# Per-tile scale table for the dense and expert MLP phase: its row layout, its per-slot copy and the scratch for the routed output scale

A Trainium2 kernel in raw Bass, reviewed for correctness before it was run.

## The reference

~~~python
import numpy as np
import jax
import jax.numpy as jnp
def _softmax(x, axis=-1):
    return jax.nn.softmax(x, axis=axis)
def _gelu(x):
    return jax.nn.gelu(x, approximate=True)
def _silu(x):
    return jax.nn.silu(x)
def _sigmoid(x):
    return jax.nn.sigmoid(x)
def _layernorm(x, axis=-1, eps=1e-05):
    m = jnp.mean(x, axis=axis, keepdims=True)
    v = jnp.var(x, axis=axis, keepdims=True)
    return (x - m) / jnp.sqrt(v + eps)
def _scatter_add(tgt, idx, src, axis=0):
    return tgt.at[idx].add(src)
def _segment_sum(src, seg, n):
    return jax.ops.segment_sum(src, seg, n)
kernel_name = 'mk_prb_d1_jaxref_r4_5c1961'
def setup_inputs(seed: int=0):
    np.random.seed(seed)
    _w = jnp.asarray
    def _L0_attn_setup():
        import jax, jax.numpy as jnp
        import numpy as np
        EPS = 1e-06
        CHUNK = 64
        GATE_LOGIT_NORMALIZER = 16.0
        NUM_HEADS = 4
        def _rms(x, w):
            return x * jax.lax.rsqrt(jnp.mean(x * x, axis=-1, keepdims=True) + EPS) * w
        def _gla_chunk(q, k, v, glog, num_heads):
            B, T, Dk = q.shape
            Dv = v.shape[-1]
            dk, dv = (Dk // num_heads, Dv // num_heads)
            Nc = T // CHUNK
            def split(x, d):
                return x.reshape(B, T, num_heads, d).transpose(0, 2, 1, 3).reshape(B, num_heads, Nc, CHUNK, d)
            q, k, v, g = (split(q, dk), split(k, dk), split(v, dv), split(glog, dk))
            b = jnp.cumsum(g, axis=3)
            scale = dk ** (-0.5)
            qe = q * jnp.exp(b) * scale
            mask = jnp.tril(jnp.ones((CHUNK, CHUNK), dtype=bool))
            A = jnp.einsum('bhncd,bhnsd->bhncs', qe, k * jnp.exp(-b))
            A = jnp.where(mask, A, 0.0)
            o_intra = jnp.einsum('bhncs,bhnsd->bhncd', A, v)
            def step(S, xs):
                qe_c, k_c, v_c, b_c = xs
                blast = b_c[:, :, -1, :]
                o_inter = jnp.einsum('bhcd,bhde->bhce', qe_c, S)
                kd = k_c * jnp.exp(blast[:, :, None, :] - b_c)
                S_new = S * jnp.exp(blast)[..., None] + jnp.einsum('bhcd,bhce->bhde', kd, v_c)
                return (S_new, o_inter)
            S0 = jnp.zeros((B, num_heads, dk, dv), q.dtype)
            xs = tuple((jnp.moveaxis(t, 2, 0) for t in (qe, k, v, b)))
            _, o_inter = jax.lax.scan(step, S0, xs)
            o = o_intra + jnp.moveaxis(o_inter, 0, 2)
            return o.reshape(B, num_heads, T, dv).transpose(0, 2, 1, 3)
        key = jax.random.key(seed)
        ks = jax.random.split(key, 12)
        B, T, Hs = (4, 512, 256)
        Dk, Dv, I, R = (128, 256, 704, 16)
        p = lambda k, s: jax.random.normal(k, s, jnp.float32) * 0.02
        return {'hidden_states': jax.random.normal(ks[0], (B, T, Hs), jnp.float32), 'attn_norm_w': jnp.ones((Hs,), jnp.float32), 'Wq': p(ks[1], (Hs, Dk)), 'Wk': p(ks[2], (Hs, Dk)), 'Wv': p(ks[3], (Hs, Dv)), 'Wg': p(ks[4], (Hs, Dv)), 'Wgk1': p(ks[5], (Hs, R)), 'Wgk2': p(ks[6], (R, Dk)), 'bgk2': jnp.zeros((Dk,), jnp.float32), 'gnorm_w': jnp.ones((Dv // NUM_HEADS,), jnp.float32), 'Wo': p(ks[7], (Dv, Hs)), 'mlp_norm_w': jnp.ones((Hs,), jnp.float32), 'W_gate': p(ks[8], (Hs, I)), 'W_up': p(ks[9], (Hs, I)), 'W_down': p(ks[10], (I, Hs))}
    _L0_attn_in = _L0_attn_setup()
    def _L0_ffn_setup():
        import jax, jax.numpy as jnp
        import numpy as np
        EPS = 1e-06
        TOP_K = 2
        def rms_norm(x, scale, eps=EPS):
            xf = x.astype(jnp.float32)
            mean_sq = jnp.mean(xf * xf, axis=-1, keepdims=True)
            return (xf * (scale.astype(jnp.float32) * jax.lax.rsqrt(mean_sq + eps))).astype(x.dtype)
        key = jax.random.key(seed)
        k0, k1, k2, k3 = jax.random.split(key, 4)
        B, S, D, H, E = (2, 512, 256, 704, 8)
        x = jax.random.normal(k0, (B, S, D), dtype=jnp.float32)
        norm_scale = jnp.ones((D,), dtype=jnp.float32)
        w_router = jax.random.normal(k1, (E, D), dtype=jnp.float32) * 0.02
        w_up = jax.random.normal(k2, (E, 2 * H, D), dtype=jnp.float32) * 0.02
        w_down = jax.random.normal(k3, (E, D, H), dtype=jnp.float32) * 0.02
        return {'x': x, 'norm_scale': norm_scale, 'w_router': w_router, 'w_up': w_up, 'w_down': w_down}
    _L0_ffn_in = _L0_ffn_setup()
    _d = {'L0_attn_hidden_states': _L0_attn_in['hidden_states'], 'L0_attn_attn_norm_w': _L0_attn_in['attn_norm_w'], 'L0_attn_Wq': _L0_attn_in['Wq'], 'L0_attn_Wk': _L0_attn_in['Wk'], 'L0_attn_Wv': _L0_attn_in['Wv'], 'L0_attn_Wg': _L0_attn_in['Wg'], 'L0_attn_Wgk1': _L0_attn_in['Wgk1'], 'L0_attn_Wgk2': _L0_attn_in['Wgk2'], 'L0_attn_bgk2': _L0_attn_in['bgk2'], 'L0_attn_gnorm_w': _L0_attn_in['gnorm_w'], 'L0_attn_Wo': _L0_attn_in['Wo'], 'L0_attn_mlp_norm_w': _L0_attn_in['mlp_norm_w'], 'L0_attn_W_gate': _L0_attn_in['W_gate'], 'L0_attn_W_up': _L0_attn_in['W_up'], 'L0_attn_W_down': _L0_attn_in['W_down'], 'L0_ffn_norm_scale': _L0_ffn_in['norm_scale'], 'L0_ffn_w_router': _L0_ffn_in['w_router'], 'L0_ffn_w_up': _L0_ffn_in['w_up'], 'L0_ffn_w_down': _L0_ffn_in['w_down']}
    _x0 = _d['L0_attn_hidden_states']
    _d['L0_attn_hidden_states'] = jax.random.normal(jax.random.fold_in(jax.random.key(seed), 1), (4, 1024, 256), dtype=_x0.dtype)
    del _x0
    return _d
def reference(L0_attn_hidden_states, L0_attn_attn_norm_w, L0_attn_Wq, L0_attn_Wk, L0_attn_Wv, L0_attn_Wg, L0_attn_Wgk1, L0_attn_Wgk2, L0_attn_bgk2, L0_attn_gnorm_w, L0_attn_Wo, L0_attn_mlp_norm_w, L0_attn_W_gate, L0_attn_W_up, L0_attn_W_down, L0_ffn_norm_scale, L0_ffn_w_router, L0_ffn_w_up, L0_ffn_w_down):
    def _L0_attn_ref(hidden_states, attn_norm_w, Wq, Wk, Wv, Wg, Wgk1, Wgk2, bgk2, gnorm_w, Wo, mlp_norm_w, W_gate, W_up, W_down):
        import jax, jax.numpy as jnp
        import numpy as np
        EPS = 1e-06
        CHUNK = 64
        GATE_LOGIT_NORMALIZER = 16.0
        NUM_HEADS = 4
        def _rms(x, w):
            return x * jax.lax.rsqrt(jnp.mean(x * x, axis=-1, keepdims=True) + EPS) * w
        def _gla_chunk(q, k, v, glog, num_heads):
            B, T, Dk = q.shape
            Dv = v.shape[-1]
            dk, dv = (Dk // num_heads, Dv // num_heads)
            Nc = T // CHUNK
            def split(x, d):
                return x.reshape(B, T, num_heads, d).transpose(0, 2, 1, 3).reshape(B, num_heads, Nc, CHUNK, d)
            q, k, v, g = (split(q, dk), split(k, dk), split(v, dv), split(glog, dk))
            b = jnp.cumsum(g, axis=3)
            scale = dk ** (-0.5)
            qe = q * jnp.exp(b) * scale
            mask = jnp.tril(jnp.ones((CHUNK, CHUNK), dtype=bool))
            A = jnp.einsum('bhncd,bhnsd->bhncs', qe, k * jnp.exp(-b))
            A = jnp.where(mask, A, 0.0)
            o_intra = jnp.einsum('bhncs,bhnsd->bhncd', A, v)
            def step(S, xs):
                qe_c, k_c, v_c, b_c = xs
                blast = b_c[:, :, -1, :]
                o_inter = jnp.einsum('bhcd,bhde->bhce', qe_c, S)
                kd = k_c * jnp.exp(blast[:, :, None, :] - b_c)
                S_new = S * jnp.exp(blast)[..., None] + jnp.einsum('bhcd,bhce->bhde', kd, v_c)
                return (S_new, o_inter)
            S0 = jnp.zeros((B, num_heads, dk, dv), q.dtype)
            xs = tuple((jnp.moveaxis(t, 2, 0) for t in (qe, k, v, b)))
            _, o_inter = jax.lax.scan(step, S0, xs)
            o = o_intra + jnp.moveaxis(o_inter, 0, 2)
            return o.reshape(B, num_heads, T, dv).transpose(0, 2, 1, 3)
        x = hidden_states
        h = _rms(x, attn_norm_w)
        q, k, v = (h @ Wq, h @ Wk, h @ Wv)
        glog = jax.nn.log_sigmoid(h @ Wgk1 @ Wgk2 + bgk2) / GATE_LOGIT_NORMALIZER
        o = _gla_chunk(q, k, v, glog, NUM_HEADS)
        g_out = (h @ Wg).reshape(o.shape)
        o = _rms(o, gnorm_w) * (g_out * jax.nn.sigmoid(g_out))
        attn_out = o.reshape(x.shape[0], x.shape[1], -1) @ Wo
        x2 = attn_out + x
        n = _rms(x2, mlp_norm_w)
        mlp = jax.nn.silu(n @ W_gate) * (n @ W_up) @ W_down
        return x2 + mlp
    def _L0_ffn_ref(x, norm_scale, w_router, w_up, w_down):
        import jax, jax.numpy as jnp
        import numpy as np
        EPS = 1e-06
        TOP_K = 2
        def rms_norm(x, scale, eps=EPS):
            xf = x.astype(jnp.float32)
            mean_sq = jnp.mean(xf * xf, axis=-1, keepdims=True)
            return (xf * (scale.astype(jnp.float32) * jax.lax.rsqrt(mean_sq + eps))).astype(x.dtype)
        skip = x
        xn = rms_norm(x, norm_scale)
        scores = jnp.einsum('bsd,ed->bse', xn, w_router)
        _, ids = jax.lax.top_k(scores, TOP_K)
        probs = jax.nn.softmax(scores, axis=-1)
        c = jnp.take_along_axis(probs, ids, axis=-1)
        h = jnp.einsum('bsd,ehd->bseh', xn, w_up)
        val, gate = jnp.split(h, 2, axis=-1)
        h = val * jax.nn.silu(gate)
        y = jnp.einsum('bseh,edh->bsed', h, w_down)
        yk = jnp.take_along_axis(y, ids[..., None], axis=2)
        out = jnp.sum(yk * c[..., None], axis=2)
        return out + skip
    x = L0_attn_hidden_states
    xn = _layernorm(x, axis=-1)
    x = x + _L0_attn_ref(xn, L0_attn_attn_norm_w, L0_attn_Wq, L0_attn_Wk, L0_attn_Wv, L0_attn_Wg, L0_attn_Wgk1, L0_attn_Wgk2, L0_attn_bgk2, L0_attn_gnorm_w, L0_attn_Wo, L0_attn_mlp_norm_w, L0_attn_W_gate, L0_attn_W_up, L0_attn_W_down) + _L0_ffn_ref(xn, L0_ffn_norm_scale, L0_ffn_w_router, L0_ffn_w_up, L0_ffn_w_down)
    return x
_drawn_inputs = setup_inputs
def setup_inputs(seed=0):
    import zlib
    import numpy as np
    out = dict(_drawn_inputs(seed))
    spreads = {'L0_attn_attn_norm_w': (1.0, 0.6),
     'L0_attn_bgk2': (0.0, 0.8),
     'L0_attn_gnorm_w': (1.0, 0.6),
     'L0_attn_mlp_norm_w': (1.0, 0.6),
     'L0_ffn_norm_scale': (1.0, 0.6)}
    factors = {'L0_attn_Wq': 2.969,
     'L0_attn_Wk': 2.96,
     'L0_attn_Wv': 2.949,
     'L0_attn_Wg': 2.994,
     'L0_attn_Wgk1': 8.0,
     'L0_attn_Wgk2': 8.0,
     'L0_attn_Wo': 2.973,
     'L0_attn_W_gate': 5.582,
     'L0_attn_W_up': 5.529,
     'L0_attn_W_down': 5.536,
     'L0_ffn_w_router': 8.0,
     'L0_ffn_w_up': 8.0,
     'L0_ffn_w_down': 8.0}
    for name, (base, spread) in spreads.items():
        noise = np.random.default_rng([zlib.crc32(name.encode()), seed]).standard_normal(out[name].shape)
        drawn = base * np.exp(spread * noise) if base else spread * noise
        out[name] = jnp.asarray(drawn.astype(out[name].dtype))
    for name, factor in factors.items():
        out[name] = (out[name] * factor).astype(out[name].dtype)
    return out
~~~

## The kernel before

This version read memory that it had not written, or went out of bounds:

~~~text
RuntimeError: Attempt to read data for sbuf tensor tab (id: 15) accessed memory that's partially uninitialized
~~~

Parts that the change does not touch are left out, as marked.

~~~python
from contextlib import ExitStack
import concourse.bass as bass
from concourse import mybir
ALU = mybir.AluOpType
ACT = mybir.ActivationFunctionType
AX = mybir.AxisListType.X
RMAX = bass.bass_isa.ReduceOp.max
F32 = mybir.dt.float32
F32R = mybir.dt.float32r
F16 = mybir.dt.float16
I32 = mybir.dt.int32
P = 128
U = 4
XS = 1024.0
WS = 8192.0
TINY = 1e-12
class Tile:
    def __init__(self, h, q):
        self.h, self.q = h, q
        self.i = h * U + q
    def back(self, k):
        d = (self.q - k) // U
        return Tile(self.h + d if d else self.h, (self.q - k) % U)
def wait(eng, sem, value):
    if isinstance(value, int) and value <= 0:
        return
    eng.wait_ge(sem, value)
def rep(ap, axis, n):
    a = ap.unsqueeze(axis)
    shape = list(a.shape)
    shape[axis] = n
    return a.to_broadcast(shape)
def program(nc, x, wqk, wvg, wgk1t, wgk2, bgk2, gnw, anw, mnw, fnw, wr, wo, wup, wdn, out):
    NTOK, D = x.shape
    NT = NTOK // P
    KD = D // P
    E = wr.shape[2]
    NH, TOPK, CH = 4, 2, 64
    DK, DV = wqk.shape[2] // 2, wvg.shape[2] // 2
    dk, dv = DK // NH, DV // NH
    QSCALE = float(dk) ** -0.5
    GSCALE = 1.0 / 16.0
    BT = 1024 // P
    R = E + 1
    NUP = wup.shape[3]
    HID = NUP // 2
    KH = (HID + P - 1) // P
    HT = HID - (KH - 1) * P
    MT = (NTOK * TOPK + E * (P - 1)) // P
    TT = NT + MT
    NSLOT = MT * P
    SL = [(0, 256), (256, 256), (512, HID - 512)]
    UPH, UPL, DNH, DNL = 0, KD * NUP, 2 * KD * NUP, 2 * KD * NUP + KH * D
    RW = DNL + KH * D
    ROW2 = NTOK + P
    assert KD == 2 and KH == 6 and NT == U * E and P == NH * dk and P == 2 * CH
    rows = nc.dram_tensor("rows", (ROW2 + NTOK, D), F32, kind="Internal").ap()
    meta = nc.dram_tensor("meta", (NSLOT, 2), I32, kind="Internal").ap()
    with ExitStack() as ctx:
        def sb(name, shape, dt=F32):
            return ctx.enter_context(nc.sbuf_tensor(name, shape, dt))
        made = {}
        def sem(name):
            if name not in made:
                made[name] = ctx.enter_context(nc.semaphore(name))
            return made[name]
        bank = [ctx.enter_context(nc.psum_tensor(f"bank{n}", [P, 512], F32)) for n in range(8)]
        ident = sb("ident", [P, P])
        ones = sb("ones", [P, P])
        tri = sb("tri", [P, P])
        fnw_sb = sb("fnw_sb", [P, KD])
        mnw_sb = sb("mnw_sb", [P, KD])
        nabs = sb("nabs", [P, 2, KD])
        nneg = sb("nneg", [P, 2, KD])
        scores = sb("scores", [P, NT, E])
        ids = sb("ids", [P, TT, 2], I32)
        tab = sb("tab", [P, TT, 4])
        etab = sb("etab", [P, TT], I32)
        ext = sb("ext", [P, 3, R])
        pairs = sb("pairs", [P, NT, TOPK, 2], I32)
        slot_i = sb("slot_i", [P, NT, TOPK], I32)
        meta_sb = sb("meta_sb", [P, MT, 2], I32)
        oneh = sb("oneh", [P, MT, E])
        iota_r = sb("iota_r", [P, E])
        ids2 = sb("ids2", [P, TT], I32)
        ptok = sb("ptok", [P, U, TOPK, 2], I32)
        pslot = sb("pslot", [P, U, TOPK], I32)
        stage_u = sb("stage_u", [P, KD, NUP])
        stage_d = sb("stage_d", [P, KH, D])
        xg = sb("xg", [P, U, D])
        idslot = sb("idslot", [P, U, 2], I32)
        tabslot = sb("tabslot", [P, U, 4])
        xT_h = sb("xT_h", [P, 2, KD, P], F16)
        xT_l = sb("xT_l", [P, 2, KD, P], F16)
        sg = sb("sg", [P, HID])
        hid = sb("hid", [P, HID])
        hT_h = sb("hT_h", [P, KH, P], F16)
        hT_l = sb("hT_l", [P, KH, P], F16)
        yo = sb("yo", [P, U, D])
        pm = sb("pm", [P, KD])
        pmn = sb("pmn", [P, KD])
        pr = sb("pr", [P, 2])
        am = sb("am", [P, 2])
        amg = sb("amg", [P, 2])
        ia = sb("ia", [P, 2])
        am2 = sb("am2", [P, 1])
        fu = sb("fu", [P, KD])
        fd = sb("fd", [P, 1])
        wall0 = (nc.sbuf_base + 31) // 32 * 32
        wall = nc.alloc_sbuf_tensor_at("wall", [P, R, RW], F16, offset=wall0)
        assert wall0 + R * RW * 2 <= nc.sbuf_usable_end
        place = [wall0 + RW * 2]
        def over(name, shape, dt=F32):
            n = 4
            for s in shape[1:]:
                n *= s
            t = nc.alloc_sbuf_tensor_at(name, shape, dt, offset=place[0])
            place[0] += (n + 31) // 32 * 32
            assert place[0] <= wall0 + R * RW * 2
            return t
        CQ, CK, CV, CR, CO = DK, 2 * DK, 3 * DK, 3 * DK + 2 * DV, 3 * DK + 2 * DV + E
        NC1 = CO + D
        w1r = over("w1r", [P, KD, NC1])
        w1h = over("w1h", [P, KD, NC1], F32R)
        w1l = over("w1l", [P, KD, NC1], F32R)
        gk1_sb = over("gk1_sb", [16, D])
        gk2_sb = over("gk2_sb", [16, DK])
        bgk = over("bgk", [P, 1])
        anw_sb = over("anw_sb", [P, KD])
        gnw_sb = over("gnw_sb", [P, 1])
        cmask = over("cmask", [P, P])
        hmask = over("hmask", [P, NH])
        smask = over("smask", [P, P])
        keep = over("keep", [P, NT + 1])
        xin = over("xin", [P, U, D])
        xn = over("xn", [P, U, D])
        xs = over("xs", [P, U, D])
        st = over("st", [P, 6])
        mv = over("mv", [P, 2, 2])
        sd = over("sd", [P, 2, 2])
        ve = over("ve", [P, 2])
        half = over("half", [P, NH])
        xr = over("xr", [P, 2, D])
        xh = over("xh", [P, 2, KD, P], F32R)
        xl = over("xl", [P, 2, KD, P], F32R)
        au = over("au", [P, P])
        mu = over("mu", [P, P])
        e1 = over("e1", [P, P])
        le = over("le", [P, P])
        gl = over("gl", [P, P])
        bs = over("bs", [P, P])
        eb = over("eb", [P, 2, P])
        enb = over("enb", [P, P])
        qe = over("qe", [P, 2, P])
        ke = over("ke", [P, 2, P])
        qbd = over("qbd", [P, 2, NH, P])
        v_sb = over("v_sb", [P, 2, DV])
        eg = over("eg", [P, DV])
        gs1 = over("gs1", [P, DV])
        gs = over("gs", [P, 2, DV])
        at = over("at", [P, NH, P])
        ken = over("ken", [P, 2, 2, P])
        tst = over("tst", [P, dv])
        fac = over("fac", [P, 1])
        sbd = over("sbd", [P, 2, NH, dv])
        sq = over("sq", [P, DV])
        ss = over("ss", [P, NH])
        rh = over("rh", [P, NH])
        rhp = over("rhp", [P, NH])
        sig = over("sig", [P, DV])
        s2e = over("s2e", [P, 2])
        og1 = over("og1", [P, DV])
        og = over("og", [P, 2, DV])
        oh_ = over("ogT_h", [P, 2, P], F32R)
        ol_ = over("ogT_l", [P, 2, P], F32R)
        x2 = over("x2", [P, 2, D])
        sq2 = over("sq2", [P, D])
        s2 = over("s2", [P, 2])
        r2 = over("r2", [P, 2])
        n_sb = over("n_sb", [P, 2, D])
        b_sb = over("b_sb", [P, 2, D])
        zrow = over("zrow", [P, D])
        padm = over("padm", [P, MT, 2], I32)
        key = over("key", [P, NT, E])
        eqm = over("eqm", [P, NT, E])
        oh1 = over("oh1", [P, NT, E])
        oh2 = over("oh2", [P, NT, E])
        ohs = over("ohs", [P, NT, E])
        sc2 = over("sc2", [P, NT, E])
        ex = over("ex", [P, NT, E])
        m1 = over("m1", [P, NT])
        m2 = over("m2", [P, NT])
        ix = over("ix", [P, NT])
        den = over("den", [P, NT])
        rden = over("rden", [P, NT])
        em2 = over("em2", [P, NT])
        tot = over("tot", [P, E, NT])
        inc = over("inc", [P, E, NT])
        zm = over("zm", [P, E, NT])
        pad = over("pad", [P, E])
        rem = over("rem", [P, E], I32)
        end = over("end", [P, E])
        start = over("start", [P, E])
        slf = over("slf", [P, NT, TOPK])
        iota_e = over("iota_e", [P, E])
        iota_e8 = over("iota_e8", [P, E])
        iota_j = over("iota_j", [P, MT])
        cmp = over("cmp", [P, MT, E])
        rj = over("rj", [P, MT])
        NCST = 14 + 4 + NH + 8
        def part(r, first, n, p=P):
            return wall[0:p, bass.ds(r, 1), first:first + n].rearrange("p o n -> p (o n)")
# ... lines 213 to 216 left out
        def run2(eng, step):
# ... lines 218 to 224 left out
            for q in range(U):
                step(E, q, NT + q)
            last = (TT - 1) // U
            with eng.Fori(E + 1, last) as h:
                for q in range(U):
                    step(h, q, (E + 1) * U + q)
            for i in range(last * U, TT + 4):
                step(i // U, i % U, i)
        block = ctx.enter_context(nc.Block())
# ... lines 234 to 244 left out
        def _(sp):
# ... lines 246 to 297 left out
            for q in range(U):
                sp.wait_ge(sem(f"meta_out{q}"), 16 * NT * TOPK // U)
            sp.dma_start(meta_sb[:], meta.rearrange("(j p) c -> p j c", p=P)).then_inc(sem("meta_in"), 16)
        @block.gpsimd
        def _(pool):
# ... lines 303 to 313 left out
            g.memset(zrow[:], 0.0).then_inc(sem("fill_ready"), 1)
            g.iota(padm[:, :, 0], pattern=[[0, MT]], base=NTOK, channel_multiplier=1).then_inc(sem("padm"), 1)
            g.memset(padm[:, :, 1], 0).then_inc(sem("padm"), 1)
            pool.wait_ge(sem("padm"), 2)
# ... lines 318 to 339 left out
            g.iota(iota_r[:], pattern=[[1, E]], base=1, channel_multiplier=0, allow_small_or_imprecise_dtypes=True).then_inc(sem("cst"), 1)
            g.iota(iota_j[:], pattern=[[P, MT]], base=0, channel_multiplier=0, allow_small_or_imprecise_dtypes=True).then_inc(sem("cst"), 1)
            g.iota(ids[:, 0:NT, 0], pattern=[[P, NT]], base=ROW2, channel_multiplier=1).then_inc(sem("cst"), 1)
            g.iota(ids[:, 0:NT, 1], pattern=[[P, NT]], base=0, channel_multiplier=1).then_inc(sem("cst"), 1)
# ... lines 344 to 393 left out
            def step(h, q, i, e=None, more=True):
                t = Tile(h, q)
                w = t.back(4)
                if i == NT:
                    pool.wait_ge(sem("tab_full"), 4)
                add = i >= 4 and i - 4 < TT
                if add:
                    pool.wait_ge(sem("y_ready"), w.i + 1)
                    wait(pool, sem("added"), w.i * 16)
                    g.tensor_copy(idslot[:, q, 1:2], ids2[:, bass.ds(w.i, 1)]).then_inc(sem("sid_ready"), 1)
                if i < TT:
                    wait(pool, sem("xt_done"), t.i - 3)
                    g.tensor_copy(idslot[:, q, 0:1], ids[:, bass.ds(t.i, 1), 0]).then_inc(sem("id_ready"), 1)
# ... lines 407 to 414 left out
                if e is not None and q < 2:
                    pool.wait_ge(sem("pr_up" if q == 0 else "pr_dn"), e + 1)
                if i < TT:
                    pool.wait_ge(sem("id_ready"), t.i + 1)
                    g.tensor_copy(tabslot[:, q, :], tab[:, bass.ds(t.i, 1), :].rearrange("p o c -> p (o c)")).then_inc(sem("tab_ready"), 1)
                    g.indirect_dma_start(out=xg[:, q, :], out_offset=None, in_=rows,
                                         in_offset=bass.IndirectOffsetOnAxis(ap=idslot[:, q, 0:1], axis=0)).then_inc(sem(f"x_gat{q}"), 16)
# ... lines 422 to 431 left out
            run2(pool, step)
            pool.wait_ge(sem("added"), 16 * TT)
        @block.scalar
        def _(act):
# ... lines 436 to 445 left out
            def body(h, q, i):
                l = Tile(h, q)
                a, b, c = l.back(1), l.back(2), l.back(3)
                A, B, C = 0 <= i - 1 < NT, 0 <= i - 2 < NT, 0 <= i - 3 < NT
# ... lines 450 to 511 left out
            def step(h, q, i, e=None, more=True):
                t = Tile(h, q)
                u, d = t.back(1), t.back(2)
                if 0 <= i - 2 < TT:
                    act.wait_ge(sem("ht_done"), d.i + 1)
                    wait(act, sem("dn_done"), d.i)
                    s.activation(hT_h[:, 0:4, :].rearrange("p c n -> p (c n)"), bank[5][:], ACT.Copy).then_inc(sem("hth_ready"), 1)
                    s.activation(hT_h[:, 4, :], bank[6][:, 0:P], ACT.Copy).then_inc(sem("hth_ready"), 1)
                    s.activation(hT_h[0:HT, 5, :], bank[6][0:HT, P:2 * P], ACT.Copy).then_inc(sem("hth_ready"), 1)
                if i < TT:
                    act.wait_ge(sem("xt_done"), t.i + 1)
                    wait(act, sem("up_done"), 3 * (t.i - 1))
                    s.activation(xT_h[:, q % 2].rearrange("p k n -> p (k n)"), bank[0][:, 0:D], ACT.Copy, scale=XS).then_inc(sem("xth_ready"), 1)
                if 0 <= i - 1 < TT:
                    act.wait_ge(sem("tab_ready"), u.i + 1)
                    for n, (o, w) in enumerate(SL):
                        act.wait_ge(sem("up_done"), 3 * u.i + n + 1)
                        wait(act, sem("h_ready"), 3 * (u.i - 1) + n + 1)
                        s.activation(sg[:, o:o + w], bank[1 + n][:, 0:w], ACT.Silu, scale=tabslot[:, u.q, 0:1]).then_inc(sem("sg_ready"), 1)
                if e is not None:
                    if q < 2:
# ... lines 533 to 537 left out
        def _(dve):
# ... lines 539 to 555 left out
            def amax_up(e, n):
                dve.wait_ge(sem("stage_u_in"), (e + 1) * 16)
                v.tensor_reduce(pm[:], stage_u[:], AX, ALU.max, apply_absolute_value=True).then_inc(sem("pm_steps"), 1)
                dve.wait_ge(sem("pm_steps"), 2 * e + 1)
                v.tensor_tensor(pmn[:], pm[:], nabs[:, n, :], ALU.mult).then_inc(sem("pm_steps"), 1)
                dve.wait_ge(sem("pm_steps"), 2 * e + 2)
                v.tensor_reduce(pr[:, 0:1], pmn[:], AX, ALU.max).then_inc(sem("pr_up"), 1)
            def amax_dn(e):
                dve.wait_ge(sem("stage_d_in"), (e + 1) * 32)
                v.tensor_reduce(pr[:, 1:2], stage_d[:].rearrange("p c n -> p (c n)"), AX, ALU.max, apply_absolute_value=True).then_inc(sem("pr_dn"), 1)
            def scale_up(e, nw):
                n = sem("su_steps")
# ... lines 568 to 596 left out
            def body(h, q, i):
                l = Tile(h, q)
                a, b, c = l.back(1), l.back(2), l.back(3)
                A, B, C = 0 <= i - 1 < NT, 0 <= i - 2 < NT, 0 <= i - 3 < NT
# ... lines 601 to 658 left out
                    dve.wait_ge(sem("sig_ready"), a.i + 1)
                    wait(dve, sem("og_ready"), a.i - 1)
                    v.tensor_tensor(gs[:, ap, :], bank[2][:, DV:2 * DV], sig[:], ALU.mult).then_inc(sem("gs_ready"), 1)
                    dve.wait_ge(sem("eb_ready"), a.i + 1)
                    wait(dve, sem("qbd_ready"), a.i - 1)
                    wait(dve, sem("o_done"), a.i - 1)
                    v.scalar_tensor_tensor(qe[:, ap, :], bank[1][:, P:2 * P], QSCALE, eb[:, ap, :], ALU.mult, ALU.mult).then_inc(sem("qe_ready"), 1)
                    dve.wait_ge(sem("enb_ready"), a.i + 1)
                    wait(dve, sem("kt_done"), a.i - 1)
                    v.tensor_tensor(ke[:, ap, :], bank[1][:, 2 * P:3 * P], enb[:], ALU.mult).then_inc(sem("ke_ready"), 1)
                if C:
                    dve.wait_ge(sem("s2_ready"), c.i + 1)
                    wait(dve, sem("r2_ready"), c.i - 1)
                    v.tensor_scalar(s2e[:, cp:cp + 1], s2[:, cp:cp + 1], 1.0 / D, 1e-6, ALU.mult, ALU.add).then_inc(sem("s2e_ready"), 1)
                if B:
                    dve.wait_ge(sem("sq_ready"), b.i + 1)
                    v.tensor_reduce(ss[:], sq[:].rearrange("p (h e) -> p h e", h=NH), AX, ALU.add).then_inc(sem("ss_ready"), 1)
                    dve.wait_ge(sem("ss_ready"), b.i + 1)
                    wait(dve, sem("rhp_ready"), b.i)
                    v.tensor_scalar(rh[:], ss[:], 1.0 / dv, 1e-6, ALU.mult, ALU.add).then_inc(sem("rh_ready"), 1)
                if i < NT:
                    dve.wait_ge(sem("sd_ready"), l.i + 1)
                    wait(dve, sem("x2_ready"), l.i - U + 1)
                    wait(dve, sem("xs_ready"), l.i - U + 1)
                    v.tensor_scalar(xn[:, q, :], xin[:, q, :], mv[:, q % 2, 0:1], sd[:, q % 2, 0:1], ALU.subtract, ALU.mult).then_inc(sem("xn_ready"), 1)
                    wait(dve, sem("t1_done"), l.i - 1)
                    wait(dve, sem(f"row_out{q % 2}"), 8 * (l.i - q % 2))
                    v.tensor_scalar(xr[:, q % 2, :], xin[:, q, :], mv[:, q % 2, 0:1], sd[:, q % 2, 1:2], ALU.subtract, ALU.mult).then_inc(sem("xr_ready"), 1)
                if B:
                    dve.wait_ge(sem("rhp_ready"), b.i + 1)
                    wait(dve, sem("og_ready"), b.i)
                    v.tensor_tensor(og1[:].rearrange("p (h e) -> p h e", h=NH), bank[5][:, 0:DV].rearrange("p (h e) -> p h e", h=NH),
                                    rep(rhp[:], 2, dv), ALU.mult).then_inc(sem("og1_ready"), 1)
            for i in range(U):
                body(0, i, i)
                if i == 0:
                    amax_up(0, 0)
                    amax_dn(0)
                if i == 1:
                    scale_up(0, mnw_sb)
                    scale_dn(0)
                if i == 2:
                    lo_up(0, 0)
                    lo_up(0, 1)
                if i == 3:
                    lo_dn(0)
            with dve.Fori(1, NT // U) as h:
                for q in range(U):
                    body(h, q, U + q)
            for i in range(NT, NT + 3):
                body(i // U, i % U, i)
            rs = [0]
            def link(ins):
                rs[0] += 1
                ins.then_inc(sem("rt_steps"), 1)
                dve.wait_ge(sem("rt_steps"), rs[0])
            flat = lambda t: t[:].rearrange("p t e -> p (t e)")
            dve.wait_ge(sem("sc_ready"), NT)
            def pick(src, m, oh):
                link(v.tensor_reduce(m[:], src[:], AX, ALU.max))
                link(v.tensor_tensor(eqm[:], src[:], rep(m[:], 2, E), ALU.is_equal))
                link(v.scalar_tensor_tensor(key[:], eqm[:], float(-E), rep(iota_e8[:], 1, NT), ALU.mult, ALU.add))
                link(v.tensor_reduce(ix[:], key[:], AX, ALU.min))
                link(v.tensor_tensor(oh[:], rep(ix[:], 2, E), rep(iota_e[:], 1, NT), ALU.is_equal))
            pick(scores, m1, oh1)
            link(v.scalar_tensor_tensor(sc2[:], oh1[:], -3.0e38, scores[:], ALU.mult, ALU.add))
            pick(sc2, m2, oh2)
            link(v.tensor_tensor(ohs[:], oh1[:], oh2[:], ALU.add))
            v.tensor_tensor(sc2[:], scores[:], rep(m1[:], 2, E), ALU.subtract).then_inc(sem("rt_ex"), 1)
            v.tensor_tensor(m2[:], m2[:], m1[:], ALU.subtract).then_inc(sem("rt_em2"), 1)
            dve.wait_ge(sem("px_done"), 1)
            link(v.tensor_copy(tot[:], bank[4][:, 256:512].rearrange("p (t e) -> p e t", e=E)))
            link(v.tensor_tensor_scan(inc[:].rearrange("p e t -> p (e t)"), zm[:].rearrange("p e t -> p (e t)"),
                                      tot[:].rearrange("p e t -> p (e t)"), 0.0, ALU.mult, ALU.add))
            link(v.tensor_scalar(pad[:], inc[:, :, NT - 1], float(P - 1), None, ALU.add))
            link(v.tensor_copy(rem[:], pad[:]))
            link(v.tensor_scalar(rem[:], rem[:], 7, 7, ALU.logical_shift_right, ALU.logical_shift_left))
            link(v.tensor_copy(pad[:], rem[:]))
            link(v.tensor_tensor_scan(end[:], ones[:, 0:E], pad[:], 0.0, ALU.mult, ALU.add))
            link(v.tensor_tensor(start[:], end[:], pad[:], ALU.subtract))
            link(v.tensor_tensor(inc[:], inc[:], tot[:], ALU.subtract))
            link(v.tensor_tensor(inc[:], inc[:], rep(start[:], 2, NT), ALU.add))
            link(v.tensor_tensor(key[:], bank[4][:, 0:256].rearrange("p (t e) -> p t e", e=E), inc[:].rearrange("p e t -> p t e"), ALU.add))
            for k, o in enumerate((oh1, oh2)):
                link(v.tensor_tensor(eqm[:], key[:], o[:], ALU.mult))
                link(v.tensor_reduce(slf[:, :, k], eqm[:], AX, ALU.add))
            v.tensor_copy(slot_i[:], slf[:]).then_inc(sem("slots_ready"), 1)
            dve.wait_ge(sem("ex_ready"), 2)
            link(v.tensor_reduce(den[:], ex[:], AX, ALU.add))
            link(v.reciprocal(rden[:], den[:]))
            v.tensor_copy(pairs[:, :, 0, 1].bitcast(F32), rden[:]).then_inc(sem("pair_ready"), 1)
            dve.wait_ge(sem("pair_ready"), 1)
            v.tensor_tensor(pairs[:, :, 1, 1].bitcast(F32), em2[:], rden[:], ALU.mult).then_inc(sem("slots_ready"), 1)
            link(v.tensor_tensor(cmp[:], rep(iota_j[:], 2, E), rep(end[:], 1, MT), ALU.is_ge))
            link(v.tensor_reduce(rj[:], cmp[:], AX, ALU.add))
            link(v.tensor_scalar(rj[:], rj[:], float(E - 1), 1.0, ALU.min, ALU.add))
            v.tensor_copy(etab[:, NT:TT], rj[:]).then_inc(sem("etab_ready"), 1)
            link(v.tensor_tensor(oneh[:], rep(rj[:], 2, E), rep(iota_r[:], 1, MT), ALU.is_equal))
            dve.wait_ge(sem("kap_ready"), 1)
            dve.wait_ge(sem("sd_steps"), 4)
            for n in range(3):
                v.tensor_scalar(tab[:, 0:NT, n], ones[:, 0:NT], ext[:, n, 0:1], None, ALU.mult).then_inc(sem("tab_dense"), 1)
            link(v.tensor_copy(ids2[:, 0:NT], ids[:, 0:NT, 1]))
            amax_up(1, 1)
            phase1_done(dve)
            def step(h, q, i, e=None, more=True):
                t = Tile(h, q)
                u, d, y = t.back(1), t.back(2), t.back(3)
                if i == NT:
                    dve.wait_ge(sem("meta_in"), 16)
                    dve.wait_ge(sem("up_lo"), 2 * R)
                    dve.wait_ge(sem("kap_ready"), R)
                    dve.wait_ge(sem("sd_steps"), 4 * R)
                    prod = stage_u[:, 0, 0:MT * E].rearrange("p (j e) -> p j e", e=E)
                    for n in range(3):
                        link(v.tensor_tensor(prod, oneh[:], rep(ext[:, n, 1:R], 1, MT), ALU.mult))
                        if n < 2:
                            v.tensor_reduce(tab[:, NT:TT, n], prod, AX, ALU.add).then_inc(sem("tab_full"), 1)
                            dve.wait_ge(sem("tab_full"), n + 1)
                        else:
                            link(v.tensor_reduce(tab[:, NT:TT, 3], prod, AX, ALU.add))
                            v.tensor_tensor(tab[:, NT:TT, 2], tab[:, NT:TT, 3], meta_sb[:, :, 1].bitcast(F32), ALU.mult).then_inc(sem("tab_full"), 1)
                    v.tensor_copy(ids[:, NT:TT, 0], meta_sb[:, :, 0]).then_inc(sem("tab_full"), 1)
                    link(v.tensor_copy(ids2[:, NT:TT], meta_sb[:, :, 0]))
                if 0 <= i - 2 < TT:
                    for n, (c0, c1, rr_, b_) in enumerate(((0, 4, P, 5), (4, 5, P, 6), (5, 6, HT, 6))):
                        dve.wait_ge(sem("hth_ready"), 3 * d.i + 3)
                        f = 0 if b_ == 5 else (c0 - 4) * P
                        v.tensor_tensor(hT_l[0:rr_, c0:c1, :].rearrange("p c n -> p (c n)"), bank[b_][0:rr_, f:f + (c1 - c0) * P],
                                        hT_h[0:rr_, c0:c1, :].rearrange("p c n -> p (c n)"), ALU.subtract).then_inc(sem("htl_ready"), 1)
                if 0 <= i - 3 < TT:
                    dve.wait_ge(sem("dn_done"), y.i + 1)
                    wait(dve, sem("added"), 16 * (y.i - 1))
                    v.tensor_scalar(yo[:, y.q, :], bank[7][:, 0:D], tabslot[:, y.q, 2:3], None, ALU.mult).then_inc(sem("y_ready"), 1)
                if i < TT:
                    dve.wait_ge(sem("xth_ready"), t.i + 1)
                    v.scalar_tensor_tensor(xT_l[:, q % 2].rearrange("p k n -> p (k n)"), bank[0][:, 0:D], XS,
                                           xT_h[:, q % 2].rearrange("p k n -> p (k n)"), ALU.mult, ALU.subtract).then_inc(sem("xtl_ready"), 1)
                if e is not None:
                    if q == 0:
                        scale_up(e, fnw_sb)
                    if q == 1:
                        scale_dn(e)
                        lo_up(e, 0)
                    if q == 2:
                        lo_up(e, 1)
                    if q == 3:
                        lo_dn(e)
                if 0 <= i - 1 < TT:
                    for n, (o, w) in enumerate(SL):
                        dve.wait_ge(sem("sg_ready"), 3 * u.i + n + 1)
                        wait(dve, sem("ht_done"), u.i)
                        v.scalar_tensor_tensor(hid[:, o:o + w], bank[1 + n][:, w:2 * w], tabslot[:, u.q, 1:2], sg[:, o:o + w],
                                               ALU.mult, ALU.mult).then_inc(sem("h_ready"), 1)
                if e is not None:
                    if q == 0:
                        amax_dn(e)
                    if q == 3 and more:
                        amax_up(e + 1, 1)
            run2(dve, step)
        @block.tensor
        def _(pe):
            m = nc.tensor
            def three(outp, hi, lo, whi, wlo, first, last):
                m.matmul(outp, hi, whi, start=first, stop=False, skip_group_check=True)
                m.matmul(outp, hi, wlo, start=False, stop=False, skip_group_check=True)
                return m.matmul(outp, lo, whi, start=False, stop=last, skip_group_check=True)
            pe.wait_ge(wsem, 16 * 12)
            for k in range(KD):
                m.matmul(bank[0][:, k * DK:(k + 1) * DK], gk1_sb[:, k * P:(k + 1) * P], gk2_sb[:], start=True, stop=True).then_inc(sem("gk_done"), 1)
            pe.wait_ge(sem("cst"), NCST)
            pe.wait_ge(sem("w1_lo"), KD)
            def body(h, q, i):
                l = Tile(h, q)
                a, b, c = l.back(1), l.back(2), l.back(3)
                A, B, C = 0 <= i - 1 < NT, 0 <= i - 2 < NT, 0 <= i - 3 < NT
                ap, bp, cp = a.q % 2, b.q % 2, c.q % 2
                if A:
                    pe.wait_ge(sem("xr_ready"), a.i + 1)
                    wait(pe, sem("xl_ready"), a.i)
                    for k in range(KD):
                        ins = m.transpose(bank[0][:, k * P:(k + 1) * P], xr[:, ap, k * P:(k + 1) * P], ident[:])
                    ins.then_inc(sem("t1_done"), 1)
                if B:
                    pe.wait_ge(sem("qbd_ready"), b.i + 1)
                    pe.wait_ge(sem("ke_ready"), b.i + 1)
                    wait(pe, sem("at_ready"), b.i)
                    m.matmul(bank[3][:], ke[:, bp, :], qbd[:, bp].rearrange("p h n -> p (h n)"), start=True, stop=True).then_inc(sem("a_done"), 1)
                    wait(pe, sem("st_steps"), 5 * b.i)
                    m.transpose(bank[4][:, P:2 * P], ke[:, bp, :], ident[:]).then_inc(sem("kt_done"), 1)
                if C:
                    pe.wait_ge(sem("og_ready"), c.i + 1)
                    wait(pe, sem("ol_ready"), c.i)
                    for k in range(KD):
                        ins = m.transpose(bank[6][:, k * P:(k + 1) * P], og[:, cp, k * P:(k + 1) * P], ident[:])
                    ins.then_inc(sem("t2_done"), 1)
                if A:
                    pe.wait_ge(sem("xl_ready"), a.i + 1)
                    wait(pe, sem("ke_ready"), a.i)
                    wait(pe, sem("sc_ready"), a.i)
                    for f in range(3):
                        for k in range(KD):
                            w = slice(f * P, (f + 1) * P)
                            three(bank[1][:, w], w1h[:, k, w], w1l[:, k, w], xh[:, ap, k, :], xl[:, ap, k, :], k == 0, k == KD - 1)
                    for k in range(KD):
                        ins = three(bank[1][:, 3 * P:3 * P + E], xh[:, ap, k, :], xl[:, ap, k, :], w1h[:, k, CR:CO], w1l[:, k, CR:CO], k == 0, k == KD - 1)
                    ins.then_inc(sem("qk_done"), 1)
                    wait(pe, sem("v_ready"), a.i)
                    wait(pe, sem("gs_ready"), a.i)
                    for k in range(KD):
                        ins = three(bank[2][:], xh[:, ap, k, :], xl[:, ap, k, :], w1h[:, k, CV:CR], w1l[:, k, CV:CR], k == 0, k == KD - 1)
                    ins.then_inc(sem("vg_done"), 1)
                if B:
                    pe.wait_ge(sem("ken_ready"), 2 * b.i + 2)
                    pe.wait_ge(sem("v_ready"), b.i + 1)
                    for c_ in range(2):
                        for n in range(NH):
                            ins = m.matmul(bank[4][n * dk:(n + 1) * dk, c_ * dv:(c_ + 1) * dv], ken[:, bp, c_, n * dk:(n + 1) * dk],
                                           v_sb[:, bp, n * dv:(n + 1) * dv], start=True, stop=True)
                    ins.then_inc(sem("m_done"), 1)
                if C:
                    pe.wait_ge(sem("ol_ready"), c.i + 1)
                    wait(pe, sem("x2_ready"), c.i)
                    for k in range(KD):
                        ins = three(bank[7][:, 0:D], oh_[:, k, :], ol_[:, k, :], w1h[:, k, CO:NC1], w1l[:, k, CO:NC1], k == 0, k == KD - 1)
                    ins.then_inc(sem("wo_done"), 1)
                if B:
                    pe.wait_ge(sem("st_steps"), 5 * b.i + 3)
                    pe.wait_ge(sem("at_ready"), b.i + 1)
                    wait(pe, sem("og1_ready"), b.i)
                    for c_ in range(2):
                        m.matmul(bank[5][c_ * CH:(c_ + 1) * CH, 0:DV], qe[:, bp, c_ * CH:(c_ + 1) * CH], sbd[:, c_].rearrange("p h e -> p (h e)"),
                                 start=True, stop=False, skip_group_check=True)
                    for n in range(NH):
                        ins = m.matmul(bank[5][:, n * dv:(n + 1) * dv], at[:, n, :], v_sb[:, bp, n * dv:(n + 1) * dv],
                                       start=False, stop=True, skip_group_check=True)
                    ins.then_inc(sem("o_done"), 1)
            for i in range(U):
                body(0, i, i)
            with pe.Fori(1, NT // U) as h:
                for q in range(U):
                    body(h, q, U + q)
# ... lines 901 to 908 left out
            def step(h, q, i, e=None, more=True):
                t = Tile(h, q)
                u, d = t.back(1), t.back(2)
                if 0 <= i - 2 < TT:
                    pe.wait_ge(sem("h_ready"), 3 * d.i + 3)
                    wait(pe, sem("htl_ready"), 3 * d.i)
# ... lines 915 to 917 left out
                    ins.then_inc(sem("ht_done"), 1)
                if i < TT:
                    pe.wait_ge(sem(f"x_gat{q}"), 16 * h + 16)
                    wait(pe, sem("xtl_ready"), t.i)
# ... lines 922 to 924 left out
                if i == NT + 1:
                    pe.wait_ge(sem("up_lo"), 2 * R)
                    pe.wait_ge(sem("dn_lo"), R)
                    pe.wait_ge(sem("etab_ready"), 1)
                if 0 <= i - 1 < TT:
                    r = pe.value_load(etab[0:1, bass.ds(u.i, 1)], min_val=0, max_val=R - 1)
                    pe.wait_ge(sem("xtl_ready"), u.i + 1)
                    for n, (o, w) in enumerate(SL):
# ... lines 933 to 937 left out
                        ins.then_inc(sem("up_done"), 1)
                if 0 <= i - 2 < TT:
                    r = pe.value_load(etab[0:1, bass.ds(d.i, 1)], min_val=0, max_val=R - 1)
                    pe.wait_ge(sem("htl_ready"), 3 * d.i + 3)
# ... lines 942 to 948 left out
def kernel(**inputs):
# ... lines 950 to 954 left out
    B, T, D = x.shape
    chunks = lambda w: np.ascontiguousarray(w.reshape(D // P, P, w.shape[-1]))
    column = lambda w: np.ascontiguousarray(w.reshape(-1, P).T)
    H = a["attn_W_gate"].shape[1]
# ... lines 959 to 978 left out
    args = [nc.dram_tensor(f"in_{k}", v.shape, mybir.dt.from_np(v.dtype), kind="ExternalInput").ap() for k, v in arrays.items()]
    args.append(nc.dram_tensor("out_x", (B * T, D), F32, kind="ExternalOutput").ap())
# ... lines 981 to 984 left out
~~~

## The change

Each of the TT token tiles has a row of `tab` holding three factors: the Silu input scale, the up-projection scale and the output scale. GpSimd copies that row into a four-slot ring, `tabslot`, so that ScalarE and VectorE can use it as a per-partition scalar. The change narrows both tables from four columns to three. The per-expert output factor, which is an intermediate before the routing probability is applied, moves into its own tensor `ysc`, so that every column of a table row is a value some engine consumes.

~~~diff
--- before.py
+++ after.py
@@ -73,9 +73,9 @@
         nabs = sb("nabs", [P, 2, KD])
         nneg = sb("nneg", [P, 2, KD])
         scores = sb("scores", [P, NT, E])
         ids = sb("ids", [P, TT, 2], I32)
-        tab = sb("tab", [P, TT, 4])
+        tab = sb("tab", [P, TT, 3])
         etab = sb("etab", [P, TT], I32)
         ext = sb("ext", [P, 3, R])
         pairs = sb("pairs", [P, NT, TOPK, 2], I32)
         slot_i = sb("slot_i", [P, NT, TOPK], I32)
@@ -88,9 +88,10 @@
         stage_u = sb("stage_u", [P, KD, NUP])
         stage_d = sb("stage_d", [P, KH, D])
         xg = sb("xg", [P, U, D])
         idslot = sb("idslot", [P, U, 2], I32)
-        tabslot = sb("tabslot", [P, U, 4])
+        tabslot = sb("tabslot", [P, U, 3])
+        ysc = sb("ysc", [P, MT])
         xT_h = sb("xT_h", [P, 2, KD, P], F16)
         xT_l = sb("xT_l", [P, 2, KD, P], F16)
         sg = sb("sg", [P, HID])
         hid = sb("hid", [P, HID])
@@ -775,10 +776,10 @@
                         if n < 2:
                             v.tensor_reduce(tab[:, NT:TT, n], prod, AX, ALU.add).then_inc(sem("tab_full"), 1)
                             dve.wait_ge(sem("tab_full"), n + 1)
                         else:
-                            link(v.tensor_reduce(tab[:, NT:TT, 3], prod, AX, ALU.add))
-                            v.tensor_tensor(tab[:, NT:TT, 2], tab[:, NT:TT, 3], meta_sb[:, :, 1].bitcast(F32), ALU.mult).then_inc(sem("tab_full"), 1)
+                            link(v.tensor_reduce(ysc[:], prod, AX, ALU.add))
+                            v.tensor_tensor(tab[:, NT:TT, 2], ysc[:], meta_sb[:, :, 1].bitcast(F32), ALU.mult).then_inc(sem("tab_full"), 1)
                     v.tensor_copy(ids[:, NT:TT, 0], meta_sb[:, :, 0]).then_inc(sem("tab_full"), 1)
                     link(v.tensor_copy(ids2[:, NT:TT], meta_sb[:, :, 0]))
                 if 0 <= i - 2 < TT:
                     for n, (c0, c1, rr_, b_) in enumerate(((0, 4, P, 5), (4, 5, P, 6), (5, 6, HT, 6))):
~~~

## The check

The check is the build for the chip, then a run in the instruction-level simulator with its race detector on. The run must end, and the outputs must be finite and agree with the reference within bounds. The ways it can end:

A. it passes
B. a data race: two accesses to the same memory (SBUF, PSUM or DRAM) that nothing orders, a PSUM bank conflict among them
C. a semaphore race: a wait that different increments can meet, or an increment or clear that is not ordered with a wait and can change what the wait sees
D. deadlock or hang: instructions wait on each other for ever, whether the build finds the cycle, the simulator stops, or the run times out
E. NaN or inf turns up in an output or on the way
F. wrong values: finite, but they differ from the reference by more than the check allows
G. a read of memory that was never written or still holds another tile's data, or an access out of bounds
H. the build refuses the kernel: no space, an operand or instruction that the hardware rules do not allow, or a check of the builder such as low-precision accumulation
I. the chip stops the program with an error

## The review, before the run

**Earlier fault.** Dense rows get columns 0 to 2 only, from `for n in range(3): v.tensor_scalar(tab[:, 0:NT, n], ...)`. GpSimd copied all four columns with `g.tensor_copy(tabslot[:, q, :], tab[:, bass.ds(t.i, 1), :]...)`, so column 3 of rows 0 to 31 was read unwritten. With three columns, every byte of a dense row is written. Routed rows get columns 0 and 1 from the two reductions and column 2 from the multiply.

**`ysc`.**
- Shape: `prod` is [P, 71, 8] (MT = 9208 // 128 = 71), so the reduction gives [P, 71], which matches `ysc`.
- Order: the write is inside `link`, which makes VectorE wait on `rt_steps` before the multiply reads `ysc`. No other visible line uses it.

**`prod` in `stage_u`.** It needs 568 of 1408 columns. `up_lo >= 2 * R` means the last low-part pass over `stage_u` has finished. Each later overwrite of `prod` follows `tab_full >= n + 1`, so the previous reduction has read it.

**`tab_full`.** The increments are column 0, column 1, column 2 and the `ids` copy, four in all. GpSimd waits for 4 at `i == NT`, before touching `ids` or `tab` for routed rows. VectorE fills the table at the start of its step NT, before it needs anything from GpSimd's step NT, so there is no cycle. GpSimd may still be reading rows below NT then; those bytes are disjoint.

**`tabslot` reuse.** Step i overwrites the slot of tile i-4 after `y_ready >= w.i + 1`. That increment follows VectorE's read of column 2. The ScalarE read of column 0 and the VectorE read of column 1 precede it through `sg_ready`, `h_ready`, `ht_done` and `dn_done`. Readers start after `tab_ready >= u.i + 1`, and VectorE inherits that through `sg_ready`. No visible index reaches column 3.

**Ids and scatter.**
- `ids2` for routed tiles is linked on VectorE before any routed `y_ready`, so GpSimd's read is ordered.
- `idslot` column 0 and `xg` are protected by `xt_done >= t.i - 3`.
- Scatters are serialised by `wait(pool, sem("added"), w.i * 16)`, so the shared DMA count is unambiguous. The Trainium skill's DMA page warns about two DMAs in flight on one semaphore; that does not arise here.
- `yo` waits for `added >= 16 * (y.i - 1)`, stricter than a four-slot ring needs. GpSimd reaches that scatter at step y+2, so VectorE's step y+3 can proceed.

**Loops.** TT = 103 and `last` = 25. The loop covers tiles 36 to 99 and the tail covers steps 100 to 106, so the last scatter is tile 102. The final wait of 16 * TT matches.

**PSUM.** Banks 1 to 3 are read by ScalarE, then by VectorE after `sg_ready`. Banks 5 and 6 are read by VectorE only after all three `hth_ready` increments. Bank 0 is read by ScalarE before VectorE. This meets the Trainium skill's PSUM rule that two engines must not share a bank and quadrant at once. The matmul-side waits on banks 1 to 3 and 7 are not shown.

**Space.** `tab` and `tabslot` shrink by 428 bytes per partition and `ysc` adds 284. The total is about 203 KB, under the roughly 208 KiB usable.

**Numerics.** The output scale is the same product as before. Normalised activations are at most 16, and 16 * 1024 = 16384 fits fp16; the high and low parts keep the precision.

**Least trusted place.** The previous run stopped at a table read that the first dense tile already makes, so the rest of the second phase may never have been exercised. The out-of-range pad ids (`NTOK + p`) in the scatter onto `out`, and the waits guarding banks 1 to 3 and 7, sit in lines not shown. The visible protocol is consistent at every count tried.

Chances: A 0.64, B 0.09, C 0.03, D 0.05, E 0.02, F 0.08, G 0.06, H 0.02, I 0.01.

Forecast: A.

## The result

The version passed the check.

## Why

The earlier run decides the main point. It stopped with "Attempt to read data for sbuf tensor tab (id: 15) accessed memory that's partially uninitialized". In that version `tab` had four columns, and the dense rows 0 to 31 got three of them, from `for n in range(3): v.tensor_scalar(tab[:, 0:NT, n], ...)`. GpSimd copied whole rows into `tabslot`, so the copy of the first dense row already took in unwritten bytes. Column 3 was only ever written for rows `NT:TT`, as an intermediate.

The change makes the set of columns written equal to the set of columns copied. Dense rows get 0, 1 and 2 from the loop. Routed rows get 0 and 1 from the two reductions and 2 from the multiply. The intermediate lives in `ysc`, which no other printed line reads or copies. The next version passed, so this repair was enough and nothing later in the second phase failed the check.

**`ysc` on one engine.** VectorE writes `ysc` and reads it in its next instruction. `link(v.tensor_reduce(ysc[:], prod, AX, ALU.add))` puts a wait on `rt_steps` between the two. The Trainium skill (VectorE: DVE Perf Modes) says that program order alone does not make such a read safe. Without `link` the multiply could have taken stale values (not run).

**Where `ysc` lies.** It is made with `sb`, ahead of `wall0`. The `over` tensors share bytes with `wall`, starting at its row 1 (by the printed shapes they end in row 6). When `ysc` is written, `dve.wait_ge(sem("up_lo"), 2 * R)` has passed, so the low parts of every up-projection are already in the wall. A `ysc` made with `over` would have overwritten weights (not run).

**`prod` in `stage_u`.** The 568 columns are written three times. `dve.wait_ge(sem("tab_full"), n + 1)` holds the second and third products until the reduction before them has finished reading.

**Hand-over to GpSimd.** `tab_full` gets four increments: columns 0, 1 and 2, and the `ids` copy. `pool.wait_ge(sem("tab_full"), 4)` stands at `i == NT`, before the first routed row is read. A wait for 3 would have left the `ids` copy unordered with GpSimd's read of it (not run).

**`tabslot` ring.** Step i reuses the slot of tile i-4 after `pool.wait_ge(sem("y_ready"), w.i + 1)`. VectorE increments `y_ready` after reading column 2. The reads of columns 0 and 1 come earlier, through `sg_ready`, `h_ready`, `ht_done` and `dn_done`.

**Last tile.** With TT = 103 the tail covers steps 100 to 106. Step 106 handles the scatter of tile 102, which agrees with the final wait for `16 * TT`.

The evidence leaves some things open. The body of `phase1_done` is in no printed line. The same holds for the matmul-side guard of bank 7 in the second phase, and for how pad ids are kept out of `out`. For banks 1 to 3 the guard is printed for each tile after the first: `pe.wait_ge(sem("h_ready"), 3 * d.i + 3)` stands before the up-projection matmuls of the next tile. The pass shows that they held in that run, not how. It gives no margin on the numbers either.

## On a chip

No chip run is shown. By `padm`, pad slots carry ids `NTOK + p`, while `out` has only NTOK rows. If the scatter goes to `out` with those ids, a chip must drop those rows; the scatter and the lines that arrange this are not printed, and nothing printed shows how the simulator handled them. The ids rest on the code, and how a chip treats them rests on nothing shown.

## The review in hindsight

The forecast was right, and the deciding step was the column count: "With three columns, every byte of a dense row is written." The review tied the old error to a whole-row copy over rows that got three of four columns. It then checked that routed rows fill the same three and that no printed reader indexes column 3. Its count of four increments on `tab_full` closed the routed half.

There is a real gap. For the dense rows the review shows that the bytes are written, but not what makes GpSimd wait for them. VectorE increments `tab_dense` three times, and no printed line waits on it. The review listed the bank guards (that of banks 1 to 3 is in fact printed, the `h_ready` wait on TensorE) and the pad ids as unseen, but did not name the wait that orders the dense writes, the printed `pr_up` wait ahead of GpSimd's row copy (`amax_up(1, 1)` raises `pr_up` after those writes on VectorE), although it guards the very read that failed before. It should have been named.

The review also did not say why `ysc` must be made with `sb` and not with `over`, which was the main placement choice in the change.

## What to carry to other kernels

When a read of unwritten memory is reported on a table copied by whole rows, list for each range of rows which columns are written, and compare that with the columns the copy takes. An intermediate kept in a spare column becomes part of every whole-row copy; give it its own tensor. For the new tensor, check that its bytes do not overlap a region already in use at that time. Check also that a wait stands between the write and the read, even on one engine.
